# A change to a kernel

A Trainium2 kernel in raw Bass. Each change is traced through the code before it is run; then its result is given, and at the end why.

## The inputs

The reference program's inputs, by name, type and shape:

~~~text
dense_ctx: float32 [2048, 16]
ids: int32 [2048, 26]
tbl_0: float32 [1000, 32]
tbl_1: float32 [1250, 32]
tbl_2: float32 [12500, 32]
tbl_3: float32 [125000, 32]
tbl_4: float32 [12500, 32]
tbl_5: float32 [1000, 32]
tbl_6: float32 [1000, 32]
tbl_7: float32 [1000, 32]
tbl_8: float32 [12500, 32]
tbl_9: float32 [125000, 32]
tbl_10: float32 [12500, 32]
tbl_11: float32 [1250, 32]
tbl_12: float32 [1000, 32]
tbl_13: float32 [1250, 32]
tbl_14: float32 [12500, 32]
tbl_15: float32 [1250, 32]
tbl_16: float32 [125000, 32]
tbl_17: float32 [12500, 32]
tbl_18: float32 [1000, 32]
tbl_19: float32 [12500, 32]
tbl_20: float32 [125000, 32]
tbl_21: float32 [12500, 32]
tbl_22: float32 [125000, 32]
tbl_23: float32 [12500, 32]
tbl_24: float32 [12500, 32]
tbl_25: float32 [1000, 32]
W_top1: float32 [272, 512]
b_top1: float32 [512]
W_top2: float32 [512, 256]
b_top2: float32 [256]
W_top3: float32 [256, 1]
L0_rec_W1: float32 [128, 26, 26]
L0_rec_b1: float32 [128]
L0_rec_W2: float32 [128, 128, 26]
L0_rec_b2: float32 [128]
~~~

## The kernel

This version passes the check below.

~~~python
from contextlib import ExitStack
import concourse.bass as bass
from concourse import mybir
F32 = mybir.dt.float32
I32 = mybir.dt.int32
ALU = mybir.AluOpType
ACT = mybir.ActivationFunctionType
B = 2048
NF = 26
K = 32
H = 128
DN = 16
M1, M2 = 512, 256
NS, ND, NE = 11, 9, 6
S0, D0, E0 = 0, NS, NS + ND
NC = ND + NE
def tri(n):
    return n * (n + 1) // 2
SS0 = 0
DD0 = SS0 + tri(NS)
ONE0 = DD0 + tri(ND)
XD0 = ONE0 + 1
R0 = XD0 + ND
SE0 = 0
EE0 = SE0 + NS * NE
R1 = EE0 + tri(NE)
C0, C1 = NF + 1, NC + 1
NCOL = C0 + C1
RXS, RXE = NS * ND, NE * ND
ZXS, ZXE = NCOL, NCOL + 1
NT = NCOL + 2
P = 128
U = P // K
TILE = 128
G = TILE // U
HG = G // 2
QG = HG // 2
PAIR = 2 * TILE
NPAIR = B // PAIR
LAST = NPAIR - 1
BANK = 512
XS, XD = 0, NS + (NS - 1) // 2
XE = XD + ND + (ND - 1) // 2
SLOTS = XE + NE + (NE - 1) // 2
VS, VC = NS * NF, NC * NC
VB = VS + VC
VL = VB + 1
assert VL <= BANK
def cyclic_parts(n):
    for d in range(n // 2 + 1):
        last = n // 2 if 2 * d == n else n
        unwrapped = min(n - d, last)
        yield d * n, 0, d, unwrapped, d
        if last > unwrapped:
            yield d * n + unwrapped, unwrapped, 0, last - unwrapped, d
def view(tensor, p0, p1, offset, dims):
    base = tensor[p0:p1, offset:offset + 1]
    return bass.AP(base.tensor, base.offset, [list(base.ap[0])] + [list(d) for d in dims])
def build(nc, t):
    with ExitStack() as ctx:
        def sb(name, shape, dt=F32):
            return ctx.enter_context(nc.sbuf_tensor(name, shape, dt))
        def pb(name, n):
            return ctx.enter_context(nc.psum_tensor(name, [P, n * BANK], F32))
        def sem(name):
            return ctx.enter_context(nc.semaphore(name))
        region_a = sb("region_a", [P, max((NF + 1) * VL, NCOL * PAIR)])
        V = region_a
        W1S = NF * VL
        SUMS = 0
        NPROD = HG * 2 * P
        prod = sb("prod", [P, 2 * NPROD])
        PROD = [0, NPROD]
        w2_sb = prod[:, NPROD:NPROD + NF * H]
        W1_RAW = NPROD + NF * H
        NDIAG = HG * U * C0
        diag = sb("diag", [P, 2 * NDIAG])
        DIAG = [0, NDIAG]
        TOPW = 8 * PAIR
        region_b = sb("region_b", [P, max(NT * P, TOPW + 3 * M1 + 4 * M2)])
        WROW = region_b
        z_sb = region_b[:, 0:2 * PAIR]
        h1_sb = region_b[:, 2 * PAIR:6 * PAIR]
        h2_sb = region_b[:, 6 * PAIR:8 * PAIR]
        wt1 = region_b[:, TOPW:TOPW + 2 * M1]
        wt1d = region_b[0:DN, TOPW + 2 * M1:TOPW + 3 * M1]
        wt2 = region_b[:, TOPW + 3 * M1:TOPW + 3 * M1 + 4 * M2]
        weights = sb("weights", [P, NT * H])
        index = [sb(f"index{n}", [P, NF], I32) for n in range(2)]
        rows = [sb(f"rows{n}", [P, NF * K]) for n in range(2)]
        x = [sb(f"x{n}", [P, SLOTS * G]) for n in range(2)]
        wt3 = sb("wt3", [P, 2])
        bt1 = sb("bt1", [P, 4])
        bt2 = sb("bt2", [P, 2])
        b2 = sb("b2", [P, 1])
        b2k = sb("b2k", [P, 1])
        ident = sb("ident", [P, P])
        turn = sb("turn", [1, 2])
        cross_s = sb("cross_s", [RXS, PAIR])
        cross_e = sb("cross_e", [RXE, PAIR])
        side = sb("side", [64, B])
        YP = 32
        sum_ps = [pb(f"sum_ps{n}", 3) for n in range(2)]
        gen = [pb(f"gen{n}", 1) for n in range(2)]
        index_in = [sem(f"index_in{n}") for n in range(2)]
        gathered = [sem(f"gathered{n}") for n in range(2)]
        w1_in, w2_in, ident_in = sem("w1_in"), sem("w2_in"), sem("ident_in")
        small_in, top_in = sem("small_in"), sem("top_in")
        turns = sem("turns")
        ident0 = sem("ident0")
        w1_sum, w1_ready = sem("w1_sum"), sem("w1_ready")
        v_summed, v_saved = sem("v_summed"), sem("v_saved")
        wrow_first, wrow_ready = sem("wrow_first"), sem("wrow_ready")
        w_turned, w_saved = sem("w_turned"), sem("w_saved")
        diag_zero, diag_set = sem("diag_zero"), sem("diag_set")
        x_ready = sem("x_ready")
        prod_ready = sem("prod_ready")
        diag_ready = sem("diag_ready")
        summed = sem("summed")
        sums_saved = sem("sums_saved")
        sums0_saved = sem("sums0_saved")
        cross_in = sem("cross_in")
        z_summed, z_saved = sem("z_summed"), sem("z_saved")
        h1_summed, h1_saved = sem("h1_summed"), sem("h1_saved")
        h2_summed, h2_saved = sem("h2_summed"), sem("h2_saved")
        y_summed, y_saved, y_out = sem("y_summed"), sem("y_saved"), sem("y_out")
        GATHERED = 16 * NF
        CROSS_IN = 16 * (NS + NE)
        SMALL_IN = 16 * 5
        TOP_IN = 16 * 3
        NTURN = -(-NT // 4)
        block = ctx.enter_context(nc.Block())
        @block.sync
        def _(sp):
            for n in range(2):
                sp.dma_start(index[n][:, :], t["ids"][n * TILE:(n + 1) * TILE, :]).then_inc(index_in[n], 16)
            sp.dma_start(prod[:, W1_RAW:W1_RAW + NF * NF], t["L0_rec_W1"].rearrange("h i j -> h (i j)")).then_inc(w1_in, 16)
            sp.dma_start(region_a[:, W1S + VB:W1S + VB + 1], t["L0_rec_b1"]).then_inc(w1_in, 16)
            sp.dma_start(w2_sb, t["L0_rec_W2"].rearrange("i l h -> i (l h)")).then_inc(w2_in, 16)
            sp.dma_start(wt3[:, :], t["W_top3"]).then_inc(small_in, 16)
            sp.dma_start(bt1[:, :], t["b_top1"]).then_inc(small_in, 16)
            sp.dma_start(bt2[:, :], t["b_top2"]).then_inc(small_in, 16)
            sp.dma_start(b2[:, :], t["L0_rec_b2"]).then_inc(small_in, 16)
            sp.dma_start(side[0:DN, :], t["dense_ctx"]).then_inc(small_in, 16)
            with sp.Fori(1, NPAIR) as j:
                for n in range(2):
                    sp.wait_ge(gathered[n], GATHERED * j)
                    sp.dma_start(index[n][:, :], t["ids"][bass.ds(j * PAIR + n * TILE, TILE), :]).then_inc(index_in[n], 16)
            sp.wait_ge(y_saved, NPAIR + 1)
            sp.dma_start(t["out"], side[YP:YP + 1, :]).then_inc(y_out, 16)
            sp.wait_ge(y_out, 16)
        @block.gpsimd
        def _(pool):
            def gather(j, n, first):
                pool.wait_ge(index_in[n], 16 * (j + 1))
                if not first:
                    pool.wait_ge(x_ready, 2 * j + n - 1)
                    pool.wait_ge(turns, 2 * j + n - 1)
                    nc.gpsimd.tensor_tensor(turn[:, 1:2], turn[:, 0:1], turn[:, 0:1], ALU.add).then_inc(turns, 1)
                for f in range(NF):
                    pool.indirect_dma_start(
                        out=rows[n][:, f * K:(f + 1) * K], out_offset=None, in_=t[f"tbl_{f}"],
                        in_offset=bass.IndirectOffsetOnAxis(ap=index[n][:, f:f + 1], axis=0),
                    ).then_inc(gathered[n], 16)
            gather(0, 0, True)
            nc.gpsimd.memset(turn[:, :], 0.0).then_inc(turns, 1)
            nc.gpsimd.memset(ident[:, :], 0.0).then_inc(ident0, 1)
            pool.wait_ge(ident0, 1)
            nc.gpsimd.affine_select(out=ident[:, :], in_=ident[:, :], compare_op=ALU.not_equal, fill=1.0, base=0,
                                    pattern=[[-1, P]], channel_multiplier=1).then_inc(ident_in, 1)
            gather(0, 1, True)
            with pool.Fori(1, NPAIR) as j:
                for n in range(2):
                    gather(j, n, False)
        @block.vector
        def _(dve):
            add, copy = nc.vector.tensor_tensor, nc.vector.tensor_copy
            nc.vector.memset(diag[:, :], 0.0).then_inc(diag_zero, 1)
            nc.vector.memset(WROW[:, C0 * P:NT * P], 0.0)
            nc.vector.memset(view(WROW, 0, P, ONE0, [[P, C0], [1, P - ONE0]]), 0.0)
            dve.wait_ge(w1_in, 32)
            add(view(V, 0, P, W1S, [[NF, NS], [1, NF]]), view(prod, 0, P, W1_RAW, [[NF, NS], [1, NF]]),
                view(prod, 0, P, W1_RAW, [[1, NS], [NF, NF]]), ALU.add)
            corner = W1_RAW + NS * NF + NS
            add(view(V, 0, P, W1S + VS, [[NC, NC], [1, NC]]), view(prod, 0, P, corner, [[NF, NC], [1, NC]]),
                view(prod, 0, P, corner, [[1, NC], [NF, NC]]), ALU.add).then_inc(w1_sum, 1)
            dve.wait_ge(w1_sum, 1)
            for first, step, n in ((W1S, NF + 1, NS), (W1S + VS, NC + 1, NC)):
                on_diagonal = view(V, 0, P, first, [[step, n]])
                last = nc.vector.tensor_scalar(on_diagonal, on_diagonal, 0.5, None, ALU.mult)
            last.then_inc(w1_ready, 1)
            dve.wait_ge(w1_ready, 1)
            for u in range(U):
                for n in range(2):
                    last = nc.vector.memset(view(diag, u * K, (u + 1) * K, DIAG[n] + u * C0 + NF, [[U * C0, HG]]), 1.0)
            last.then_inc(diag_set, 1)
            nc.vector.memset(view(prod, 0, P, PROD[0] + ONE0, [[2 * P, HG]]), 1.0)
            def v(l, i, j, dims):
                if i >= NS > j:
                    i, j, dims = j, i, [(a, c, b, n) for a, b, c, n in dims]
                start, width = (i * NF + j, NF) if i < NS else (VS + (i - NS) * NC + j - NS, NC)
                return view(V, 0, P, l * VL + start, [[a * VL + b * width + c, n] for a, b, c, n in dims])
            def w(col, row, dims):
                return view(WROW, 0, P, col * P + row, [[a * P + b, n] for a, b, n in dims])
            def columns(lo, hi, first_col, row0, n, f0, symmetric=False):
                for r, i, j, count, d in cyclic_parts(n):
                    out = w(first_col, row0 + r, [(1, 0, hi - lo), (0, 1, count)])
                    direct = v(lo, f0 + i, f0 + j, [(1, 0, 0, hi - lo), (0, 1, 1, count)])
                    if symmetric:
                        add(out, direct, v(f0 + j, f0 + i, lo, [(0, 0, 1, hi - lo), (1, 1, 0, count)]), ALU.add)
                    else:
                        copy(out, direct)
            def columns_rest(lo, hi, first_col, row0, n, f0):
                for r, i, j, count, d in cyclic_parts(n):
                    if d:
                        out = w(first_col, row0 + r, [(1, 0, hi - lo), (0, 1, count)])
                        add(out, out, v(f0 + i, f0 + j, lo, [(0, 0, 1, hi - lo), (1, 1, 0, count)]), ALU.add)
            columns(NF, NF + 1, NF, SS0, NS, S0)
            columns(NF, NF + 1, NF, DD0, ND, D0)
            copy(w(ZXS, 0, [(0, ND, NS), (0, 1, ND)]), v(NF, S0, D0, [(0, 1, 0, NS), (0, 0, 1, ND)]))
            copy(w(ZXE, 0, [(0, ND, NE), (0, 1, ND)]), v(NF, E0, D0, [(0, 1, 0, NE), (0, 0, 1, ND)]))
            dve.wait_ge(v_saved, NS)
            columns(S0, D0, S0, SS0, NS, S0)
            dve.wait_ge(v_saved, NS + ND)
            columns(D0, E0, D0, DD0, ND, D0)
            columns(S0, D0, S0, DD0, ND, D0, True)
            def finish_weights():
                dve.wait_ge(v_saved, NF)
                dve.wait_ge(small_in, SMALL_IN)
                columns(D0, NF, D0, SS0, NS, S0, True)
                columns(E0, NF, E0, DD0, ND, D0, True)
                copy(w(0, ONE0, [(1, 0, C0)]), view(V, 0, P, VB, [[VL, C0]]))
                add(w(C0, SE0, [(1, 0, ND), (0, NS, NE), (0, 1, NS)]),
                    v(D0, S0, E0, [(1, 0, 0, ND), (0, 0, 1, NE), (0, 1, 0, NS)]),
                    v(E0, S0, D0, [(0, 0, 1, ND), (1, 0, 0, NE), (0, 1, 0, NS)]), ALU.add)
                copy(w(C0 + ND, SE0, [(1, 0, NE + 1), (0, NS, NE), (0, 1, NS)]),
                     v(E0, S0, E0, [(1, 0, 0, NE + 1), (0, 0, 1, NE), (0, 1, 0, NS)]))
                columns(D0, E0, C0, EE0, NE, E0, True)
                columns(E0, NF, C0 + ND, EE0, NE, E0)
                columns(NF, NF + 1, C0 + NC, EE0, NE, E0)
                nc.vector.tensor_scalar(b2k[:, :], b2[:, :], float(K), None, ALU.mult).then_inc(wrow_first, 1)
                dve.wait_ge(wrow_first, 1)
                columns_rest(D0, NF, D0, SS0, NS, S0)
                columns_rest(S0, D0, S0, DD0, ND, D0)
                columns_rest(E0, NF, E0, DD0, ND, D0)
                columns_rest(D0, E0, C0, EE0, NE, E0)
                for e in range(NE):
                    out = w(C0 + ND + e, SE0 + e * NS, [(1, 0, NE - e), (0, 1, NS)])
                    add(out, out, v(S0, E0 + e, E0 + e, [(0, 0, 1, NE - e), (1, 0, 0, NS)]), ALU.add)
                out = w(C0, SE0, [(1, 0, ND), (0, NS, NE), (0, 1, NS)])
                add(out, out, v(S0, E0, D0, [(0, 0, 1, ND), (0, 1, 0, NE), (1, 0, 0, NS)]), ALU.add).then_inc(wrow_ready, 1)
            mul = nc.vector.tensor_tensor
            def products(n, h):
                xt, at = x[n], h * HG
                def p(row, dims):
                    return view(prod, 0, P, PROD[h] + row, dims + [[2 * P, HG]])
                def xs(slot, dims):
                    return view(xt, 0, P, slot * G + at, dims + [[1, HG]])
                for first_row, slot, m in ((SS0, XS, NS), (DD0, XD, ND), (P + EE0, XE, NE)):
                    shifts = (m + 1) // 2
                    mul(p(first_row, [[m, shifts], [1, m]]), xs(slot, [[0, shifts], [G, m]]),
                        xs(slot, [[G, shifts], [G, m]]), ALU.mult)
                    if m % 2 == 0:
                        mul(p(first_row + m * shifts, [[1, m // 2]]), xs(slot, [[G, m // 2]]),
                            xs(slot + m // 2, [[G, m // 2]]), ALU.mult)
                mul(p(P + SE0, [[NS, NE], [1, NS]]), xs(XE, [[G, NE], [0, NS]]), xs(XS, [[0, NE], [G, NS]]), ALU.mult)
                copy(p(XD0, [[1, ND]]), xs(XD, [[G, ND]])).then_inc(prod_ready, 1)
            def transposes(j, n):
                dve.wait_ge(gathered[n], GATHERED * (j + 1))
                for slot, f, m in ((XS, S0, NS), (XS + NS, S0, (NS - 1) // 2), (XD, D0, ND), (XD + ND, D0, (ND - 1) // 2),
                                   (XE, E0, NE), (XE + NE, E0, (NE - 1) // 2)):
                    last = nc.vector.transpose(x[n][:, slot * G:(slot + m) * G], rows[n][:, f * K:(f + m) * K])
                last.then_inc(x_ready, 1)
                dve.wait_ge(x_ready, 2 * j + n + 1)
            def tile(j, n):
                dve.wait_ge(diag_ready, 4 * j + 2 * n - 2)
                transposes(j, n)
                for h in range(2):
                    dve.wait_ge(summed, 8 * j + 4 * n + 2 * h - 2)
                    products(n, h)
            transposes(0, 0)
            products(0, 0)
            finish_weights()
            dve.wait_ge(v_summed, NF)
            nc.vector.memset(view(prod, 0, P, PROD[1] + ONE0, [[2 * P, HG]]), 1.0)
            products(0, 1)
            transposes(0, 1)
            for h in range(2):
                dve.wait_ge(summed, 2 * h + 2)
                products(1, h)
            with dve.Fori(1, NPAIR) as j:
                for n in range(2):
                    tile(j, n)
        @block.scalar
        def _(act):
            for l in range(NF):
                act.wait_ge(v_summed, l + 1)
                nc.scalar.copy(region_a[:, l * VL:(l + 1) * VL], sum_ps[l % 2][:, 0:VL]).then_inc(v_saved, 1)
            def diagonal(n, h):
                for u in range(U):
                    for slot, a, m in ((XS, S0, NS), (XD, D0, ND), (XE, E0, NE)):
                        last = nc.scalar.copy(
                            view(diag, u * K, (u + 1) * K, DIAG[h] + u * C0 + a, [[1, m], [U * C0, HG]]),
                            view(x[n], u * K, (u + 1) * K, slot * G + h * HG, [[G, m], [1, HG]]))
                last.then_inc(diag_ready, 1)
            def save_sums(n, q):
                ps, at = sum_ps[q % 2], SUMS + n * TILE + q * QG * U
                nc.scalar.copy(view(region_a, 0, R0, at, [[PAIR, C0], [QG // 2 * U, 2], [1, QG // 2 * U]]),
                               view(ps, 0, R0, 0, [[1, C0], [BANK, 2], [C0, QG // 2 * U]])).then_inc(sums0_saved, 1)
                nc.scalar.copy(view(region_a, 0, R1, at + C0 * PAIR, [[PAIR, C1], [1, QG * U]]),
                               view(ps, 0, R1, 2 * BANK, [[1, C1], [C1, QG * U]])).then_inc(sums_saved, 1)
            def save_z(p, n=PAIR):
                act.wait_ge(z_summed, 2 * p + 2)
                for i in range(2):
                    nc.scalar.activation(z_sb[:, i * PAIR:i * PAIR + n], gen[0][:, i * PAIR:i * PAIR + n],
                                         ACT.Identity, bias=b2k[:, :] if i else 0.0).then_inc(z_saved, 1)
            def save_h1(p, n=PAIR):
                for m in range(4):
                    if m % 2 == 0:
                        act.wait_ge(h1_summed, 4 * p + m + 2)
                    nc.scalar.activation(h1_sb[:, m * PAIR:m * PAIR + n], gen[1 - m // 2][:, m % 2 * PAIR:m % 2 * PAIR + n],
                                         ACT.Relu, bias=bt1[:, m:m + 1]).then_inc(h1_saved, 1)
            def save_h2(p, n=PAIR):
                act.wait_ge(h2_summed, 2 * p + 2)
                for m in range(2):
                    nc.scalar.activation(h2_sb[:, m * PAIR:m * PAIR + n], gen[1][:, m * PAIR:m * PAIR + n], ACT.Relu,
                                         bias=bt2[:, m:m + 1]).then_inc(h2_saved, 1)
            def save_y(p, at, n=PAIR):
                act.wait_ge(y_summed, p + 1)
                nc.scalar.copy(side[YP:YP + 1, bass.ds(at, n)], gen[1][0:1, 0:n]).then_inc(y_saved, 1)
            def lay_cross(quarters, at=0, n=PAIR):
                act.wait_ge(sums0_saved, quarters)
                for f0, m, cross in ((S0, NS, cross_s), (E0, NE, cross_e)):
                    for f in range(m):
                        c = (f0 + f) * PAIR + at
                        act.dma_start(cross[f * ND:(f + 1) * ND, at:at + n],
                                      region_a[XD0:R0, c:c + n]).then_inc(cross_in, 16)
            def pair(j, first=False):
                for n in range(2):
                    for q in range(4):
                        act.wait_ge(summed, 8 * j + 4 * n + q + 1)
                        save_sums(n, q)
                        if not first and (n, q) == (0, 1):
                            save_h1(j - 1)
                        if not first and (n, q) == (0, 3):
                            save_h2(j - 1)
                        if q % 2 and not n:
                            if q == 1:
                                act.wait_ge(x_ready, 2 * j + 2)
                            diagonal(1, q // 2)
                lay_cross(8 * j + 8)
                act.wait_ge(x_ready, 2 * j + 3)
                for h in range(2):
                    diagonal(0, h)
                if not first:
                    save_y(j - 1, (j - 1) * PAIR)
                save_z(j)
            def last_pair():
                for q in range(4):
                    act.wait_ge(summed, 8 * LAST + q + 1)
                    save_sums(0, q)
                    if q == 1:
                        save_h1(LAST - 1)
                lay_cross(8 * LAST + 4, 0, TILE)
                save_h2(LAST - 1)
                save_y(LAST - 1, (LAST - 1) * PAIR)
                save_z(LAST, TILE)
                act.wait_ge(x_ready, 2 * NPAIR)
                for h in range(2):
                    diagonal(1, h)
                save_h1(LAST, TILE)
                for q in range(4):
                    act.wait_ge(summed, 8 * LAST + q + 5)
                    save_sums(1, q)
                    if q == 1:
                        save_h2(LAST, TILE)
                lay_cross(8 * NPAIR, TILE, TILE)
                save_y(LAST, LAST * PAIR, TILE)
                save_z(NPAIR, TILE)
                save_h1(NPAIR, TILE)
                save_h2(NPAIR, TILE)
                save_y(NPAIR, LAST * PAIR + TILE, TILE)
            act.wait_ge(diag_set, 1)
            act.wait_ge(x_ready, 1)
            for h in range(2):
                diagonal(0, h)
            for q in range(NTURN):
                m = min(4, NT - 4 * q)
                act.wait_ge(w_turned, q + 1)
                nc.scalar.copy(weights[:, 4 * q * H:(4 * q + m) * H], gen[q % 2][:, 0:m * H]).then_inc(w_saved, 1)
            act.dma_start(wt1, t["W_top1"][0:2 * H, :].rearrange("(c p) n -> p c n", p=P)).then_inc(top_in, 16)
            act.dma_start(wt1d, t["W_top1"][2 * H:2 * H + DN, :]).then_inc(top_in, 16)
            act.dma_start(wt2, t["W_top2"].rearrange("(c p) n -> p c n", p=P)).then_inc(top_in, 16)
            pair(0, first=True)
            with act.Fori(1, LAST) as j:
                pair(j)
            last_pair()
        @block.tensor
        def _(pe):
            pe.wait_ge(w2_in, 16)
            pe.wait_ge(w1_ready, 1)
            for l in range(NF):
                if l >= 2:
                    pe.wait_ge(v_saved, l - 1)
                nc.tensor.matmul(sum_ps[l % 2][:, 0:VL], w2_sb[:, l * H:(l + 1) * H], region_a[:, W1S:W1S + VL],
                                 start=True, stop=True).then_inc(v_summed, 1)
            def turn_weights():
                pe.wait_ge(ident_in, 1)
                pe.wait_ge(wrow_ready, 1)
                for q in range(NTURN):
                    if q >= 2:
                        pe.wait_ge(w_saved, q - 1)
                    for c in range(4 * q, min(4 * q + 4, NT)):
                        last = nc.tensor.transpose(gen[q % 2][:, c % 4 * H:(c % 4 + 1) * H], WROW[:, c * P:(c + 1) * P], ident[:, :])
                    last.then_inc(w_turned, 1)
            def sums(n, h, q):
                ps = sum_ps[q % 2]
                for g in range(QG):
                    gh = (q % 2) * QG + g
                    p, d = PROD[h] + gh * 2 * P, DIAG[h] + gh * U * C0
                    o = (g // (QG // 2)) * BANK + g % (QG // 2) * U * C0
                    nc.tensor.matmul(ps[0:R0, o:o + U * C0], prod[:, p:p + R0], diag[:, d:d + U * C0], start=True, stop=True)
                    o = 2 * BANK + g * U * C1
                    last = nc.tensor.matmul(ps[0:R1, o:o + U * C1], prod[:, p + P:p + P + R1],
                                            view(diag, 0, P, d + D0, [[C0, U], [1, C1]]), start=True, stop=True)
                last.then_inc(summed, 1)
            def weight(block_rows, c):
                return weights[0:block_rows, c * H:(c + 1) * H]
            def saved(block_rows, c, at, n):
                return view(region_a, 0, block_rows, SUMS + c * PAIR + at, [[1, n]])
            def h1(p, at, n=PAIR):
                pe.wait_ge(z_saved, 2 * p + 2)
                for m in range(4):
                    out = gen[1 - m // 2][:, m % 2 * PAIR:m % 2 * PAIR + n]
                    for c in range(2):
                        nc.tensor.matmul(out, wt1[:, c * M1 + m * P:c * M1 + (m + 1) * P], z_sb[:, c * PAIR:c * PAIR + n],
                                         start=c == 0, stop=False)
                    nc.tensor.matmul(out, wt1d[:, m * P:(m + 1) * P], side[0:DN, bass.ds(at, n)],
                                     start=False, stop=True).then_inc(h1_summed, 1)
            def h2(p, n=PAIR):
                pe.wait_ge(h1_saved, 4 * p + 4)
                for m in range(2):
                    for c in range(4):
                        last = nc.tensor.matmul(gen[1][:, m * PAIR:m * PAIR + n], wt2[:, c * M2 + m * P:c * M2 + (m + 1) * P],
                                                h1_sb[:, c * PAIR:c * PAIR + n], start=c == 0, stop=c == 3)
                    last.then_inc(h2_summed, 1)
            def y(p, n=PAIR):
                pe.wait_ge(h2_saved, 2 * p + 2)
                for c in range(2):
                    last = nc.tensor.matmul(gen[1][0:1, 0:n], wt3[:, c:c + 1], h2_sb[:, c * PAIR:c * PAIR + n],
                                            start=c == 0, stop=c == 1)
                last.then_inc(y_summed, 1)
            def quarter(j, n, q):
                if q % 2 == 0:
                    pe.wait_ge(prod_ready, 4 * j + 2 * n + q // 2 + 1)
                    pe.wait_ge(diag_ready, 4 * j + 2 * n + q // 2 + 1)
                sums(n, q // 2, q)
            def z(p, quarters, at=0, n=PAIR):
                z1, z2 = gen[0][:, 0:n], gen[0][:, PAIR:PAIR + n]
                pe.wait_ge(sums0_saved, quarters)
                for a in range(NF):
                    nc.tensor.matmul(z2, weight(R0, a), saved(R0, a, at, n), start=a == 0, stop=False)
                pe.wait_ge(sums_saved, quarters)
                for a in range(NC):
                    last = nc.tensor.matmul(z2, weight(R1, C0 + a), saved(R1, C0 + a, at, n), start=False, stop=a == NC - 1)
                last.then_inc(z_summed, 1)
                nc.tensor.matmul(z1, weight(R0, NF), saved(R0, NF, at, n), start=True, stop=False)
                nc.tensor.matmul(z1, weight(R1, C0 + NC), saved(R1, C0 + NC, at, n), start=False, stop=False)
                pe.wait_ge(cross_in, CROSS_IN * (p + 1))
                nc.tensor.matmul(z1, weight(RXS, ZXS), cross_s[:, at:at + n], start=False, stop=False)
                nc.tensor.matmul(z1, weight(RXE, ZXE), cross_e[:, at:at + n], start=False, stop=True).then_inc(z_summed, 1)
            def pair(j):
                for n in range(2):
                    for q in range(4):
                        pe.wait_ge(sums_saved, 8 * j + 4 * n + q - 1)
                        quarter(j, n, q)
                        if (n, q) == (0, 1):
                            h1(j - 1, (j - 1) * PAIR)
                        if (n, q) == (0, 3):
                            h2(j - 1)
                y(j - 1)
                z(j, 8 * j + 8)
            def last_pair():
                for n in range(2):
                    if n:
                        h1(LAST, LAST * PAIR, TILE)
                    for q in range(4):
                        pe.wait_ge(sums_saved, 8 * LAST + 4 * n + q - 1)
                        quarter(LAST, n, q)
                        if (n, q) == (0, 1):
                            h1(LAST - 1, (LAST - 1) * PAIR)
                        if (n, q) == (1, 1):
                            h2(LAST, TILE)
                    if n:
                        y(LAST, TILE)
                        z(NPAIR, 8 * NPAIR, TILE, TILE)
                    else:
                        h2(LAST - 1)
                        y(LAST - 1)
                        z(LAST, 8 * LAST + 4, 0, TILE)
                h1(NPAIR, LAST * PAIR + TILE, TILE)
                h2(NPAIR, TILE)
                y(NPAIR, TILE)
            for n in range(2):
                for q in range(4):
                    if n or q >= 2:
                        pe.wait_ge(sums_saved, 4 * n + q - 1)
                    else:
                        pe.wait_ge(v_saved, NF - 1 + q)
                    quarter(0, n, q)
                    if (n, q) == (0, 1):
                        turn_weights()
            pe.wait_ge(w_saved, NTURN)
            z(0, 8)
            pe.wait_ge(top_in, TOP_IN)
            pe.wait_ge(small_in, SMALL_IN)
            with pe.Fori(1, LAST) as j:
                pair(j)
            last_pair()
def kernel(**inputs):
    import numpy as np
    import concourse.bacc as bacc
    from concourse.bass_utils import run_bass_kernel_spmd
    nc = bacc.Bacc("TRN2", target_bir_lowering=False, num_devices=1)
    a = {name: np.asarray(v) for name, v in inputs.items()}
    a["L0_rec_W2"] = a["L0_rec_W2"].transpose(1, 2, 0)
    a["dense_ctx"] = a["dense_ctx"].reshape(B // TILE, U, G, DN).transpose(3, 0, 2, 1).reshape(DN, B)
    a["b_top1"] = a["b_top1"].reshape(M1 // P, P).T
    a["b_top2"] = a["b_top2"].reshape(M2 // P, P).T
    a["W_top3"] = a["W_top3"].reshape(M2 // P, P).T
    a["L0_rec_b1"] = a["L0_rec_b1"].reshape(H, 1)
    a["L0_rec_b2"] = a["L0_rec_b2"].reshape(H, 1)
    arrays, t = {}, {}
    for name, v in a.items():
        arrays[name] = np.ascontiguousarray(v)
        t[name] = nc.dram_tensor(name, v.shape, mybir.dt.from_np(v.dtype), kind="ExternalInput").ap()
    t["out"] = nc.dram_tensor("out", (1, B), F32, kind="ExternalOutput").ap()
    build(nc, t)
    r = run_bass_kernel_spmd(nc, [arrays], core_ids=[0])
    y = r.results[0]["out"]
    return y.reshape(B // TILE, G, U).transpose(0, 2, 1).reshape(B, 1)
~~~

## The check

Each version is built for the chip and then run in the instruction-level simulator with its race detector on. The run must end, and the outputs must be finite and agree with the reference within bounds. A version can fail by a data race, a semaphore race, a deadlock, NaN or inf, wrong values, a read of memory that it has not written, or a refusal by the build. The simulator fills memory that was never written with NaN and refuses most reads of bytes that still belong to an earlier tile.

## Change 1, to the kernel above

~~~diff
--- before.py
+++ after.py
@@ -5,6 +5,7 @@
 I32 = mybir.dt.int32
 ALU = mybir.AluOpType
 ACT = mybir.ActivationFunctionType
+P = 128
 B = 2048
 NF = 26
 K = 32
@@ -12,7 +13,8 @@
 DN = 16
 M1, M2 = 512, 256
 NS, ND, NE = 11, 9, 6
-S0, D0, E0 = 0, NS, NS + ND
+S0, E0, D0 = 0, NS, NS + NE
+NX = NS + NE
 NC = ND + NE
 def tri(n):
     return n * (n + 1) // 2
@@ -26,10 +28,10 @@
 R1 = EE0 + tri(NE)
 C0, C1 = NF + 1, NC + 1
 NCOL = C0 + C1
-RXS, RXE = NS * ND, NE * ND
-ZXS, ZXE = NCOL, NCOL + 1
+XA = P // NX
+CROSS = ((0, XA), (XA, ND))
+ZX = NCOL
 NT = NCOL + 2
-P = 128
 U = P // K
 TILE = 128
 G = TILE // U
@@ -96,8 +98,7 @@
         b2k = sb("b2k", [P, 1])
         ident = sb("ident", [P, P])
         turn = sb("turn", [1, 2])
-        cross_s = sb("cross_s", [RXS, PAIR])
-        cross_e = sb("cross_e", [RXE, PAIR])
+        cross = [sb(f"cross{i}", [(hi - lo) * NX, PAIR]) for i, (lo, hi) in enumerate(CROSS)]
         side = sb("side", [64, B])
         YP = 32
         sum_ps = [pb(f"sum_ps{n}", 3) for n in range(2)]
@@ -125,7 +126,7 @@
         h2_summed, h2_saved = sem("h2_summed"), sem("h2_saved")
         y_summed, y_saved, y_out = sem("y_summed"), sem("y_saved"), sem("y_out")
         GATHERED = 16 * NF
-        CROSS_IN = 16 * (NS + NE)
+        CROSS_IN = 16 * len(CROSS)
         SMALL_IN = 16 * 5
         TOP_IN = 16 * 3
         NTURN = -(-NT // 4)
@@ -142,10 +143,18 @@
             sp.dma_start(bt2[:, :], t["b_top2"]).then_inc(small_in, 16)
             sp.dma_start(b2[:, :], t["L0_rec_b2"]).then_inc(small_in, 16)
             sp.dma_start(side[0:DN, :], t["dense_ctx"]).then_inc(small_in, 16)
+            def lay_cross(quarters, at=0, n=PAIR):
+                sp.wait_ge(sums0_saved, quarters)
+                for tile, (lo, hi) in zip(cross, CROSS):
+                    sp.dma_start(tile[:, at:at + n].rearrange("(d f) b -> d f b", f=NX),
+                                 view(region_a, XD0 + lo, XD0 + hi, SUMS + at, [[PAIR, NX], [1, n]])).then_inc(cross_in, 16)
             with sp.Fori(1, NPAIR) as j:
                 for n in range(2):
                     sp.wait_ge(gathered[n], GATHERED * j)
                     sp.dma_start(index[n][:, :], t["ids"][bass.ds(j * PAIR + n * TILE, TILE), :]).then_inc(index_in[n], 16)
+                lay_cross(8 * j)
+            lay_cross(8 * LAST + 4, 0, TILE)
+            lay_cross(8 * NPAIR, TILE, TILE)
             sp.wait_ge(y_saved, NPAIR + 1)
             sp.dma_start(t["out"], side[YP:YP + 1, :]).then_inc(y_out, 16)
             sp.wait_ge(y_out, 16)
@@ -217,37 +226,38 @@
                         add(out, out, v(f0 + i, f0 + j, lo, [(0, 0, 1, hi - lo), (1, 1, 0, count)]), ALU.add)
             columns(NF, NF + 1, NF, SS0, NS, S0)
             columns(NF, NF + 1, NF, DD0, ND, D0)
-            copy(w(ZXS, 0, [(0, ND, NS), (0, 1, ND)]), v(NF, S0, D0, [(0, 1, 0, NS), (0, 0, 1, ND)]))
-            copy(w(ZXE, 0, [(0, ND, NE), (0, 1, ND)]), v(NF, E0, D0, [(0, 1, 0, NE), (0, 0, 1, ND)]))
+            for i, (lo, hi) in enumerate(CROSS):
+                for f0, m in ((S0, NS), (E0, NE)):
+                    copy(w(ZX + i, f0, [(0, NX, hi - lo), (0, 1, m)]), v(NF, D0 + lo, f0, [(0, 1, 0, hi - lo), (0, 0, 1, m)]))
             dve.wait_ge(v_saved, NS)
-            columns(S0, D0, S0, SS0, NS, S0)
-            dve.wait_ge(v_saved, NS + ND)
-            columns(D0, E0, D0, DD0, ND, D0)
-            columns(S0, D0, S0, DD0, ND, D0, True)
+            columns(S0, E0, S0, SS0, NS, S0)
+            dve.wait_ge(v_saved, NX)
+            columns(E0, D0, E0, SS0, NS, S0, True)
             def finish_weights():
                 dve.wait_ge(v_saved, NF)
                 dve.wait_ge(small_in, SMALL_IN)
                 columns(D0, NF, D0, SS0, NS, S0, True)
-                columns(E0, NF, E0, DD0, ND, D0, True)
+                columns(D0, NF, D0, DD0, ND, D0)
+                columns(S0, D0, S0, DD0, ND, D0, True)
                 copy(w(0, ONE0, [(1, 0, C0)]), view(V, 0, P, VB, [[VL, C0]]))
-                add(w(C0, SE0, [(1, 0, ND), (0, NS, NE), (0, 1, NS)]),
+                add(w(C0 + NE, SE0, [(1, 0, ND), (0, NS, NE), (0, 1, NS)]),
                     v(D0, S0, E0, [(1, 0, 0, ND), (0, 0, 1, NE), (0, 1, 0, NS)]),
                     v(E0, S0, D0, [(0, 0, 1, ND), (1, 0, 0, NE), (0, 1, 0, NS)]), ALU.add)
-                copy(w(C0 + ND, SE0, [(1, 0, NE + 1), (0, NS, NE), (0, 1, NS)]),
-                     v(E0, S0, E0, [(1, 0, 0, NE + 1), (0, 0, 1, NE), (0, 1, 0, NS)]))
-                columns(D0, E0, C0, EE0, NE, E0, True)
-                columns(E0, NF, C0 + ND, EE0, NE, E0)
+                for lo, m, col in ((E0, NE, C0), (NF, 1, C0 + NC)):
+                    copy(w(col, SE0, [(1, 0, m), (0, NS, NE), (0, 1, NS)]),
+                         v(lo, S0, E0, [(1, 0, 0, m), (0, 0, 1, NE), (0, 1, 0, NS)]))
+                columns(D0, NF, C0 + NE, EE0, NE, E0, True)
+                columns(E0, D0, C0, EE0, NE, E0)
                 columns(NF, NF + 1, C0 + NC, EE0, NE, E0)
                 nc.vector.tensor_scalar(b2k[:, :], b2[:, :], float(K), None, ALU.mult).then_inc(wrow_first, 1)
                 dve.wait_ge(wrow_first, 1)
-                columns_rest(D0, NF, D0, SS0, NS, S0)
+                columns_rest(E0, NF, E0, SS0, NS, S0)
                 columns_rest(S0, D0, S0, DD0, ND, D0)
-                columns_rest(E0, NF, E0, DD0, ND, D0)
-                columns_rest(D0, E0, C0, EE0, NE, E0)
+                columns_rest(D0, NF, C0 + NE, EE0, NE, E0)
                 for e in range(NE):
-                    out = w(C0 + ND + e, SE0 + e * NS, [(1, 0, NE - e), (0, 1, NS)])
+                    out = w(C0 + e, SE0 + e * NS, [(1, 0, NE - e), (0, 1, NS)])
                     add(out, out, v(S0, E0 + e, E0 + e, [(0, 0, 1, NE - e), (1, 0, 0, NS)]), ALU.add)
-                out = w(C0, SE0, [(1, 0, ND), (0, NS, NE), (0, 1, NS)])
+                out = w(C0 + NE, SE0, [(1, 0, ND), (0, NS, NE), (0, 1, NS)])
                 add(out, out, v(S0, E0, D0, [(0, 0, 1, ND), (0, 1, 0, NE), (1, 0, 0, NS)]), ALU.add).then_inc(wrow_ready, 1)
             mul = nc.vector.tensor_tensor
             def products(n, h):
@@ -328,13 +338,6 @@
             def save_y(p, at, n=PAIR):
                 act.wait_ge(y_summed, p + 1)
                 nc.scalar.copy(side[YP:YP + 1, bass.ds(at, n)], gen[1][0:1, 0:n]).then_inc(y_saved, 1)
-            def lay_cross(quarters, at=0, n=PAIR):
-                act.wait_ge(sums0_saved, quarters)
-                for f0, m, cross in ((S0, NS, cross_s), (E0, NE, cross_e)):
-                    for f in range(m):
-                        c = (f0 + f) * PAIR + at
-                        act.dma_start(cross[f * ND:(f + 1) * ND, at:at + n],
-                                      region_a[XD0:R0, c:c + n]).then_inc(cross_in, 16)
             def pair(j, first=False):
                 for n in range(2):
                     for q in range(4):
@@ -348,7 +351,6 @@
                             if q == 1:
                                 act.wait_ge(x_ready, 2 * j + 2)
                             diagonal(1, q // 2)
-                lay_cross(8 * j + 8)
                 act.wait_ge(x_ready, 2 * j + 3)
                 for h in range(2):
                     diagonal(0, h)
@@ -361,7 +363,6 @@
                     save_sums(0, q)
                     if q == 1:
                         save_h1(LAST - 1)
-                lay_cross(8 * LAST + 4, 0, TILE)
                 save_h2(LAST - 1)
                 save_y(LAST - 1, (LAST - 1) * PAIR)
                 save_z(LAST, TILE)
@@ -374,7 +375,6 @@
                     save_sums(1, q)
                     if q == 1:
                         save_h2(LAST, TILE)
-                lay_cross(8 * NPAIR, TILE, TILE)
                 save_y(LAST, LAST * PAIR, TILE)
                 save_z(NPAIR, TILE)
                 save_h1(NPAIR, TILE)
@@ -422,7 +422,7 @@
                     nc.tensor.matmul(ps[0:R0, o:o + U * C0], prod[:, p:p + R0], diag[:, d:d + U * C0], start=True, stop=True)
                     o = 2 * BANK + g * U * C1
                     last = nc.tensor.matmul(ps[0:R1, o:o + U * C1], prod[:, p + P:p + P + R1],
-                                            view(diag, 0, P, d + D0, [[C0, U], [1, C1]]), start=True, stop=True)
+                                            view(diag, 0, P, d + NS, [[C0, U], [1, C1]]), start=True, stop=True)
                 last.then_inc(summed, 1)
             def weight(block_rows, c):
                 return weights[0:block_rows, c * H:(c + 1) * H]
@@ -467,8 +467,10 @@
                 nc.tensor.matmul(z1, weight(R0, NF), saved(R0, NF, at, n), start=True, stop=False)
                 nc.tensor.matmul(z1, weight(R1, C0 + NC), saved(R1, C0 + NC, at, n), start=False, stop=False)
                 pe.wait_ge(cross_in, CROSS_IN * (p + 1))
-                nc.tensor.matmul(z1, weight(RXS, ZXS), cross_s[:, at:at + n], start=False, stop=False)
-                nc.tensor.matmul(z1, weight(RXE, ZXE), cross_e[:, at:at + n], start=False, stop=True).then_inc(z_summed, 1)
+                for i, (lo, hi) in enumerate(CROSS):
+                    last = nc.tensor.matmul(z1, weight((hi - lo) * NX, ZX + i), cross[i][:, at:at + n],
+                                            start=False, stop=i == len(CROSS) - 1)
+                last.then_inc(z_summed, 1)
             def pair(j):
                 for n in range(2):
                     for q in range(4):
~~~

### Trace

1. The diff, hunk by hunk.
- `P = 128` moves up. `S0, E0, D0 = 0, 11, 17`, and `NX = 17`.
- `XA = 128 // 17 = 7`, `CROSS = ((0, 7), (7, 9))`, `ZX = 43`; NT stays 45.
- `cross_s`, `cross_e` become `cross[0]` of [119, 256] and `cross[1]` of [34, 256].
- `CROSS_IN` goes from 272 to 32.
- `lay_cross` leaves ACT for SP, with two DMAs instead of 17. It waits on `sums0_saved`, reads `region_a`, writes `cross` and increments `cross_in`.
- DVE weight building: ZX columns, `columns`, the SE/EE blocks and `columns_rest` are reordered for S, E, D.
- The three ACT calls of `lay_cross` are removed.
- In `sums`, the second matmul reads `diag` from `d + NS` instead of `d + D0`.
- In `z`, the cross matmuls loop over CROSS.

2. Does SP lay cross the right number of times? The loop has j = 1..7 and calls `lay_cross(8 * j)`, with thresholds 8..56 for pairs 0..6. Then come 60 (columns 0:128) and 64 (columns 128:256). That is nine layings of 32. PE waits `CROSS_IN * (p + 1)` with p = 0..8, so 32..288. The counts match.

3. Can SP deadlock? In trip j = 1 it waits `gathered[n] >= 416`, loads ids of pair 1, then waits `sums0_saved >= 8`. Those eight saves need x of pair 0 only. ACT's `x_ready >= 2j+3` needs the gather of pair 1, whose index DMA is already issued. Trip j = 4 has loaded ids of pair 4 before it waits for 32, which belongs to pair 3. In trip 7 the 56 belongs to pair 6. The values 60 and 64 come from `save_sums` in `last_pair`; between them ACT waits for z_summed 16, which needs cross_in 256, supplied by the laying at 60. No cycle is found.

4. Can pair j+1 overwrite `region_a` while SP's DMA reads it? ACT's `save_z(j)` waits `z_summed >= 2j + 2`. The second increment of a pair sits behind `pe.wait_ge(cross_in, CROSS_IN * (p + 1))`, so both DMAs have reached full count before the next `save_sums`. For the last pair, the first laying reads columns 0:128 of each block while the later saves write 128:256.

5. Can SP overwrite `cross` while PE reads it? The next laying needs eight more `sums0_saved` (four in the last pair), which ACT issues after `save_z` of the pair before. That follows the matmul that read `cross`. The same chain keeps two layings from sharing `cross_in` in flight. No race here.

6. Is the DMA destination legal? `tile[:, at:at+n].rearrange("(d f) b -> d f b", f=NX)` steps 17 partitions in dim 0 and one partition in dim 1. The Trainium skill's DMA page warns that an SBUF-side pattern whose non-leading dim steps whole partitions builds and runs but mis-addresses on the chip: the later steps go along the row of the dim-0 partition. It exempts a destination walked through a DGE shape register. If the simulator follows that reading, partitions 1..16 of `cross[0]` are never written and the matmul into z1 would read unwritten memory. If it takes the flat index, row d*17+f receives the product of D field d and field f. The printed lines do not decide which. This stays an open hazard.

7. Do the ZX weights match that layout? `w(ZX + i, f0, [(0, NX, hi - lo), (0, 1, m)])` puts row (d-lo)*17+f0+k from `v(NF, D0 + lo, f0, ...)`. For f0 = 0 the swap in `v` gives row f and column D. For f0 = 11 both indices are at least NS and the NC layout is used. The copy is split at NS, so each call stays in one layout. Closed.

8. Does the second block of sums match? `diag` columns 11..26 are E (6), D (9) and one: C1 = 16. Weights C0+0..5 are E, C0+6..14 D, C0+15 one. `w(C0 + NE, ...)` is D and `columns(E0, D0, C0, ...)` is E. Matches.

9. Are V planes ready before they are read? `columns(S0, E0, ...)` reads l = 0..10 after `v_saved >= 11`. The E columns on SS rows read l = 11..16 and S planes after 17. All else follows `v_saved >= NF`, except plane `NF`, whose first reads follow `w1_ready`. Closed.

10. Does each `v` call stay in one layout? `v` picks one start and width: for i < NS, `i * NF + j` with width 26; otherwise `VS + (i-NS)*15 + j-NS`, VS = 286. In the new SS calls that add, the last operand has l in S, row in S, and a column within 11..25 inside a width-26 row: right. The EE calls with lo = 17 have both indices at least 11: right.

11. Another call is `columns(S0, D0, S0, DD0, ND, D0, True)`. Before, S0..D0 was 0..11, S only, and E had its own `columns(E0, NF, E0, DD0, ...)`. Now D0 = 17, so it covers S and E together. The direct operand `v(0, 17+i, 17+j, ...)` steps l over 17 planes and is right. The other is `v(f0 + j, f0 + i, lo, [(0, 0, 1, 17), (1, 1, 0, count)])` with lo = 0.
 - 17+i >= NS > 0 triggers the swap: start = 0*26 + 17+i, and the 17-long dim steps one row of width 26.
 - Field 10: 260+17+i = 277+i, inside the S rows, right.
 - Field 11 (first E): 286+17+i = 303+i. V's entry for (11, 17+i) is 286 + 0*15 + 6+i = 292+i. Wrong element.
 - Field 16: 416+17+i = 433+i, where 286+75+6+i = 367+i is right.
 
12. Is this out of bounds or unwritten? The largest address is 16*26+25 = 441, under VL = 512, in planes already saved. The values are finite and wrong, so no memory check objects.

13. Does `columns_rest` mend it? `columns_rest(S0, D0, S0, DD0, ND, D0)` calls `v(f0 + i, f0 + j, lo, [(0, 0, 1, 17), ...])` with lo = 0, takes the same swap and reads the same wrong rows for E. For each DD row and E column, the V[D][D, E] parts are replaced by unrelated coefficients. This covers 45 rows by 6 columns, all fed to `z2` through `weight(R0, a)` for a = 11..16. No other block supplies D·D·E.

14. Is the size enough to fail? For distinct fields two of the three terms of each D·D·E coefficient are wrong, 270 coefficients in all, in a sum feeding every output. That is far above fp32 rounding. The input scale is not printed, so a small chance remains that it hides.

15. Weighing. The wrong rows of step 11 occur on every schedule and give finite wrong z2. The partition-stepping destination of step 6 could show NaN or unwritten memory earlier if modelled as the chip, or a refusal. Synchronisation closes through `save_z` and `cross_in`. The forecast is wrong values, from the S-and-E range crossing NS.

Verdict before the run: it gives wrong values (chance of passing: 4 in 100).

### Result

The version was refused by the build.

~~~text
AssertionError: Cannot rearrange SBTensorHandle or PSumTensorHandle across different partitions
  line 540, in kernel: build(nc, t)
  line 134, in build: @block.sync
  line 155, in _: lay_cross(8 * j)
  line 149, in lay_cross: sp.dma_start(tile[:, at:at + n].rearrange("(d f) b -> d f b", f=NX),
~~~

## Trying a fix

The refusal comes from `lay_cross`, the line step 6 left open. `tile[:, at:at + n].rearrange("(d f) b -> d f b", f=NX)` splits the partition axis of `cross[0]`, 119 = 7 * 17, into two dims, and the message forbids that for an SBUF tensor. The change brought this line in. A repair must write the rows with partitions in dim 0 alone. The unsplit slice already lists row d * 17 + f in the source's order, and `wt1`, two dims filled from three, shows that the sides may be shaped differently. This keeps two DMAs and the `ZX` weights. The refusal hid step 11's fault: with `D0` = 17, `columns(S0, D0, S0, DD0, ND, D0, True)` crosses `NS`, and `columns_rest` repeats it. Both need splitting at `E0`.

~~~diff
--- before.py
+++ after.py
@@ -147,5 +147,5 @@
                 sp.wait_ge(sums0_saved, quarters)
                 for tile, (lo, hi) in zip(cross, CROSS):
-                    sp.dma_start(tile[:, at:at + n].rearrange("(d f) b -> d f b", f=NX),
+                    sp.dma_start(tile[:, at:at + n],
                                  view(region_a, XD0 + lo, XD0 + hi, SUMS + at, [[PAIR, NX], [1, n]])).then_inc(cross_in, 16)
             with sp.Fori(1, NPAIR) as j:
@@ -239,5 +239,6 @@
                 columns(D0, NF, D0, SS0, NS, S0, True)
                 columns(D0, NF, D0, DD0, ND, D0)
-                columns(S0, D0, S0, DD0, ND, D0, True)
+                columns(S0, E0, S0, DD0, ND, D0, True)
+                columns(E0, D0, E0, DD0, ND, D0, True)
                 copy(w(0, ONE0, [(1, 0, C0)]), view(V, 0, P, VB, [[VL, C0]]))
                 add(w(C0 + NE, SE0, [(1, 0, ND), (0, NS, NE), (0, 1, NS)]),
@@ -253,5 +254,6 @@
                 dve.wait_ge(wrow_first, 1)
                 columns_rest(E0, NF, E0, SS0, NS, S0)
-                columns_rest(S0, D0, S0, DD0, ND, D0)
+                columns_rest(S0, E0, S0, DD0, ND, D0)
+                columns_rest(E0, D0, E0, DD0, ND, D0)
                 columns_rest(D0, NF, C0 + NE, EE0, NE, E0)
                 for e in range(NE):
~~~

Both sides hold 119 * n and 34 * n elements in the same order, so `CROSS_IN` stays 32 and no wait changes. The split calls keep every operand of `v` in one layout: S columns swap into the width-26 rows, E columns stay in the width-15 block. The main risk is that a destination of two dims, whose partition axis matches two source dims, is refused; `wt1` shows the mismatch only along the free axis. A pass is the likelier result. Chance of passing: 77 in 100.

The patched version passed the check.

The run confirms that the build takes the unsplit destination and that the outputs agree with the reference; it was not run on a chip. The patch cures the refused access and adds no wait. It gives up nothing of the change: SP still lays `cross` with two DMAs a time. The splits at `E0` follow from the arithmetic of `v`, but no run tested them without the DMA hunk, or that hunk without them.

## Why change 1 failed

The deciding rule is in the message: an `SBTensorHandle` or `PSumTensorHandle` may not be rearranged across partitions. Before the change `lay_cross` sliced whole partition ranges, `cross[f * ND:(f + 1) * ND, at:at + n]`, so no partition dimension was split.

The second rule is that a range over the row index of `v`, taken after its swap, must stay on one side of `NS`, because the call picks a single start and width. A range over the plane `l` may cross `NS`. Before the change `S0` to `D0` was 0 to 11, and E had calls of its own. The refused build never reached this fault.

The patched destination steps partitions in dim 0 only, as the Trainium skill's DMA page requires, so the patch cures the access rather than hiding it.

On a chip. The build refuses this version, so no program exists and nothing reaches a chip.

The trace in hindsight. Step 6 quoted the right expression but said "The printed lines do not decide which", weighing only two addressings by the simulator. It took for granted that the builder would accept the split pattern. The printed code hinted otherwise: the DRAM side uses `rearrange` freely, while SBUF patterns that need more dims go through `view`, which keeps `list(base.ap[0])` as the sole partition dimension. The hazard on the DMA page concerns a pattern that gets built; here `rearrange` refuses first. Step 15 mentioned a refusal but ranked it below wrong values, although a build check precedes any value.

Steps 11 to 13 hold on recount. The patched version does not have that fault; it splits both calls into `S0, E0` and `E0, D0`. That the fault alone would fail the check was not run.

To carry over. When a change calls `rearrange` on an SBUF or PSUM tensor, check that it does not reach across partitions, as a split of the partition dimension does, and settle that build rule before weighing values. When fields are renumbered, check that no range over the index by which a helper picks one of two layouts crosses the boundary between them.
